# Layer 2 of the DLRM tower recomputed with units on partitions, the final dot product moved to TensorE, and one combined output store

A Trainium2 kernel in raw Bass, reviewed for correctness before it was run.

## The reference

~~~python
import numpy as np
import jax
import jax.numpy as jnp
def _softmax(x, axis=-1):
    return jax.nn.softmax(x, axis=axis)
def _gelu(x):
    return jax.nn.gelu(x, approximate=True)
def _silu(x):
    return jax.nn.silu(x)
def _sigmoid(x):
    return jax.nn.sigmoid(x)
def _layernorm(x, axis=-1, eps=1e-05):
    m = jnp.mean(x, axis=axis, keepdims=True)
    v = jnp.var(x, axis=axis, keepdims=True)
    return (x - m) / jnp.sqrt(v + eps)
def _scatter_add(tgt, idx, src, axis=0):
    return tgt.at[idx].add(src)
def _segment_sum(src, seg, n):
    return jax.ops.segment_sum(src, seg, n)
kernel_name = 'mk_dlrm_tower_d1_rec_r8_f61194'
def setup_inputs(seed: int=0):
    np.random.seed(seed)
    _w = jnp.asarray
    def _rec_inputs():
        import jax
        import jax.numpy as jnp
        _tk = jax.random.key(seed)
        ids = jnp.stack([jax.random.randint(jax.random.fold_in(_tk, 200 + f), (512,), 0, v, jnp.int32) for f, v in enumerate([1250, 1250, 1250, 1250, 1000, 1250, 1000, 125000, 1000, 1250, 1250, 1000, 12500, 12500, 1000, 1000, 1000, 1000, 1000, 1000, 1250, 12500, 1250, 1000, 1000, 1000])], axis=1)
        tbl_0 = 0.05 * jax.random.normal(jax.random.fold_in(_tk, 500 + 0), (1250, 128), jnp.float32)
        tbl_1 = 0.05 * jax.random.normal(jax.random.fold_in(_tk, 500 + 1), (1250, 128), jnp.float32)
        tbl_2 = 0.05 * jax.random.normal(jax.random.fold_in(_tk, 500 + 2), (1250, 128), jnp.float32)
        tbl_3 = 0.05 * jax.random.normal(jax.random.fold_in(_tk, 500 + 3), (1250, 128), jnp.float32)
        tbl_4 = 0.05 * jax.random.normal(jax.random.fold_in(_tk, 500 + 4), (1000, 128), jnp.float32)
        tbl_5 = 0.05 * jax.random.normal(jax.random.fold_in(_tk, 500 + 5), (1250, 128), jnp.float32)
        tbl_6 = 0.05 * jax.random.normal(jax.random.fold_in(_tk, 500 + 6), (1000, 128), jnp.float32)
        tbl_7 = 0.05 * jax.random.normal(jax.random.fold_in(_tk, 500 + 7), (125000, 128), jnp.float32)
        tbl_8 = 0.05 * jax.random.normal(jax.random.fold_in(_tk, 500 + 8), (1000, 128), jnp.float32)
        tbl_9 = 0.05 * jax.random.normal(jax.random.fold_in(_tk, 500 + 9), (1250, 128), jnp.float32)
        tbl_10 = 0.05 * jax.random.normal(jax.random.fold_in(_tk, 500 + 10), (1250, 128), jnp.float32)
        tbl_11 = 0.05 * jax.random.normal(jax.random.fold_in(_tk, 500 + 11), (1000, 128), jnp.float32)
        tbl_12 = 0.05 * jax.random.normal(jax.random.fold_in(_tk, 500 + 12), (12500, 128), jnp.float32)
        tbl_13 = 0.05 * jax.random.normal(jax.random.fold_in(_tk, 500 + 13), (12500, 128), jnp.float32)
        tbl_14 = 0.05 * jax.random.normal(jax.random.fold_in(_tk, 500 + 14), (1000, 128), jnp.float32)
        tbl_15 = 0.05 * jax.random.normal(jax.random.fold_in(_tk, 500 + 15), (1000, 128), jnp.float32)
        tbl_16 = 0.05 * jax.random.normal(jax.random.fold_in(_tk, 500 + 16), (1000, 128), jnp.float32)
        tbl_17 = 0.05 * jax.random.normal(jax.random.fold_in(_tk, 500 + 17), (1000, 128), jnp.float32)
        tbl_18 = 0.05 * jax.random.normal(jax.random.fold_in(_tk, 500 + 18), (1000, 128), jnp.float32)
        tbl_19 = 0.05 * jax.random.normal(jax.random.fold_in(_tk, 500 + 19), (1000, 128), jnp.float32)
        tbl_20 = 0.05 * jax.random.normal(jax.random.fold_in(_tk, 500 + 20), (1250, 128), jnp.float32)
        tbl_21 = 0.05 * jax.random.normal(jax.random.fold_in(_tk, 500 + 21), (12500, 128), jnp.float32)
        tbl_22 = 0.05 * jax.random.normal(jax.random.fold_in(_tk, 500 + 22), (1250, 128), jnp.float32)
        tbl_23 = 0.05 * jax.random.normal(jax.random.fold_in(_tk, 500 + 23), (1000, 128), jnp.float32)
        tbl_24 = 0.05 * jax.random.normal(jax.random.fold_in(_tk, 500 + 24), (1000, 128), jnp.float32)
        tbl_25 = 0.05 * jax.random.normal(jax.random.fold_in(_tk, 500 + 25), (1000, 128), jnp.float32)
        _rk = jax.random.fold_in(_tk, 7)
        r_bottom_output = -0.000520686 + 1.00062 * jax.random.normal(jax.random.fold_in(_rk, 101), (512, 128), jnp.float32)
        W_top1 = 0.0456912 * jax.random.normal(jax.random.fold_in(_tk, 801), (479, 512), jnp.float32)
        W_top2 = 0.0441942 * jax.random.normal(jax.random.fold_in(_tk, 802), (512, 256), jnp.float32)
        W_top3 = 0.0625 * jax.random.normal(jax.random.fold_in(_tk, 803), (256, 1), jnp.float32)
        b_top1 = jnp.zeros((512,), jnp.float32)
        b_top2 = jnp.zeros((256,), jnp.float32)
        return (r_bottom_output, ids, tbl_0, tbl_1, tbl_2, tbl_3, tbl_4, tbl_5, tbl_6, tbl_7, tbl_8, tbl_9, tbl_10, tbl_11, tbl_12, tbl_13, tbl_14, tbl_15, tbl_16, tbl_17, tbl_18, tbl_19, tbl_20, tbl_21, tbl_22, tbl_23, tbl_24, tbl_25, W_top1, b_top1, W_top2, b_top2, W_top3)
    r_bottom_output, ids, tbl_0, tbl_1, tbl_2, tbl_3, tbl_4, tbl_5, tbl_6, tbl_7, tbl_8, tbl_9, tbl_10, tbl_11, tbl_12, tbl_13, tbl_14, tbl_15, tbl_16, tbl_17, tbl_18, tbl_19, tbl_20, tbl_21, tbl_22, tbl_23, tbl_24, tbl_25, W_top1, b_top1, W_top2, b_top2, W_top3 = _rec_inputs()
    def _L0_rec_setup():
        import jax, jax.numpy as jnp
        import numpy as np
        NUM_FEATURES = 27
        _TRIU_I, _TRIU_J = np.triu_indices(NUM_FEATURES, k=1)
        key = jax.random.key(seed)
        k1, k2 = jax.random.split(key)
        bottom_output = jax.random.normal(k1, (2048, 128), dtype=jnp.float32)
        embeddings = jax.random.normal(k2, (2048, 26, 128), dtype=jnp.float32)
        return {'bottom_output': bottom_output, 'embeddings': embeddings}
    _L0_rec_all = _L0_rec_setup()
    _L0_rec_in = {k: v for k, v in _L0_rec_all.items() if k in ()}
    del _L0_rec_all
    return {'r_bottom_output': r_bottom_output, 'ids': ids, 'tbl_0': tbl_0, 'tbl_1': tbl_1, 'tbl_2': tbl_2, 'tbl_3': tbl_3, 'tbl_4': tbl_4, 'tbl_5': tbl_5, 'tbl_6': tbl_6, 'tbl_7': tbl_7, 'tbl_8': tbl_8, 'tbl_9': tbl_9, 'tbl_10': tbl_10, 'tbl_11': tbl_11, 'tbl_12': tbl_12, 'tbl_13': tbl_13, 'tbl_14': tbl_14, 'tbl_15': tbl_15, 'tbl_16': tbl_16, 'tbl_17': tbl_17, 'tbl_18': tbl_18, 'tbl_19': tbl_19, 'tbl_20': tbl_20, 'tbl_21': tbl_21, 'tbl_22': tbl_22, 'tbl_23': tbl_23, 'tbl_24': tbl_24, 'tbl_25': tbl_25, 'W_top1': W_top1, 'b_top1': b_top1, 'W_top2': W_top2, 'b_top2': b_top2, 'W_top3': W_top3}
def reference(r_bottom_output, ids, tbl_0, tbl_1, tbl_2, tbl_3, tbl_4, tbl_5, tbl_6, tbl_7, tbl_8, tbl_9, tbl_10, tbl_11, tbl_12, tbl_13, tbl_14, tbl_15, tbl_16, tbl_17, tbl_18, tbl_19, tbl_20, tbl_21, tbl_22, tbl_23, tbl_24, tbl_25, W_top1, b_top1, W_top2, b_top2, W_top3):
    import jax
    import jax.numpy as jnp
    def _L0_rec_ref(bottom_output, embeddings):
        import jax, jax.numpy as jnp
        import numpy as np
        NUM_FEATURES = 27
        _TRIU_I, _TRIU_J = np.triu_indices(NUM_FEATURES, k=1)
        all_emb = jnp.concatenate([bottom_output[:, None, :], embeddings], axis=1)
        gram = jnp.einsum('bfd,bgd->bfg', all_emb, all_emb)
        return gram[:, _TRIU_I, _TRIU_J]
    e = jnp.stack([tbl_0[ids[:, 0]], tbl_1[ids[:, 1]], tbl_2[ids[:, 2]], tbl_3[ids[:, 3]], tbl_4[ids[:, 4]], tbl_5[ids[:, 5]], tbl_6[ids[:, 6]], tbl_7[ids[:, 7]], tbl_8[ids[:, 8]], tbl_9[ids[:, 9]], tbl_10[ids[:, 10]], tbl_11[ids[:, 11]], tbl_12[ids[:, 12]], tbl_13[ids[:, 13]], tbl_14[ids[:, 14]], tbl_15[ids[:, 15]], tbl_16[ids[:, 16]], tbl_17[ids[:, 17]], tbl_18[ids[:, 18]], tbl_19[ids[:, 19]], tbl_20[ids[:, 20]], tbl_21[ids[:, 21]], tbl_22[ids[:, 22]], tbl_23[ids[:, 23]], tbl_24[ids[:, 24]], tbl_25[ids[:, 25]]], axis=1)
    z = _L0_rec_ref(r_bottom_output, e)
    z = z.reshape(z.shape[0], -1)
    h = jnp.concatenate([z, r_bottom_output], axis=1)
    h = jnp.maximum(h @ W_top1 + b_top1, 0.0)
    h = jnp.maximum(h @ W_top2 + b_top2, 0.0)
    y = h @ W_top3
    return y
_drawn_inputs = setup_inputs
def setup_inputs(seed=0):
    import zlib
    import numpy as np
    out = dict(_drawn_inputs(seed))
    spreads = {'b_top1': (0.0, 0.1), 'b_top2': (0.0, 0.1)}
    factors = {}
    for name, (base, spread) in spreads.items():
        noise = np.random.default_rng([zlib.crc32(name.encode()), seed]).standard_normal(out[name].shape)
        drawn = base * np.exp(spread * noise) if base else spread * noise
        out[name] = jnp.asarray(drawn.astype(out[name].dtype))
    for name, factor in factors.items():
        out[name] = (out[name] * factor).astype(out[name].dtype)
    return out
~~~

## The kernel before

This version passed the check below.

~~~python
from contextlib import ExitStack
import concourse.bass as bass
from concourse import mybir
P = 128
B = 512
D = 128
FIELDS = 26
FEATS = FIELDS + 1
TILES = B // P
QUAD = 32
QUADS = P // QUAD
ONEHOT = [4, 6, 8, 11, 14, 15, 16, 17, 18]
GATHERED = [f for f in range(FIELDS) if f not in ONEHOT]
NH = len(ONEHOT)
NG = len(GATHERED)
LOOKED = 1 + NH
FEATURE_OF_SLOT = [0] + [1 + f for f in ONEHOT + GATHERED]
ROWS = 1000
OH_P = 125
OH_J = ROWS // OH_P
WHOLE = OH_P // 16 * 16
HALF = OH_J * D // 2
DELTAS = FEATS // 2
PAIRS = FEATS * DELTAS
ZCH = 3
PAIR_CHUNKS = [[0], [1, 2]]
ZI = FEATS // ZCH
ZK = ZI * DELTAS
H1 = 512
H2 = 256
N1 = H1 // P
GROUP_SIZES = [4, 4, 4, 3, 2]
GROUPS = [list(range(sum(GROUP_SIZES[:g]), sum(GROUP_SIZES[:g + 1]))) for g in range(len(GROUP_SIZES))]
HALVES = 2
PER_BANK = QUAD // HALVES
WEIGHT_LOADS = 6
RAW_BUFS = 3
SPLIT_BUFS = 3
EMB_BUFS = 3
WARM_UP = 22
ALU = mybir.AluOpType
ACT = mybir.ActivationFunctionType
F32 = mybir.dt.float32
F32R = mybir.dt.float32r
I32 = mybir.dt.int32
U32 = mybir.dt.uint32
def work_order():
    steps = [("warm", 0), ("ids", 0), ("onehot", 0), ("prepare", 0), ("ids", 1), ("prepare", 1)]
    between = {0: [("bottom", 0), ("bottom_out", 0)], 1: [("turn", 0, 0)], 2: [("turn", 0, 1)], 3: [("turn", 0, 2)],
               4: [("turn", 0, 3)], 5: [("turn", 0, 4), ("turn", 1, 0)], 7: [("turn", 1, 1)],
               8: [("turn", 1, 2), ("turn", 1, 3)]}
    for n in range(NH):
        steps.append(("product", n))
        if n + 1 < NH:
            steps.append(("onehot", n + 1))
        if n + 2 < NH:
            steps += [("ids", n + 2), ("prepare", n + 2)]
        steps.append(("product_out", n))
        steps += between.get(n, [])
    return steps + [
        ("base", 0, 0), ("gram", 0, 0), ("turn", 1, 4), ("gram", 0, 1), ("relayout", 0), ("turn", 2, 0), ("pack", 0),
        ("gram", 1, 0), ("pairs", 0, 0), ("pairs", 0, 1), ("base", 0, 1), ("turn", 2, 1),
        ("gram", 1, 1), ("relayout", 1), ("pack", 1),
        ("layer1", 0, 0), ("layer1", 0, 1), ("turn", 2, 2), ("pairs", 1, 0), ("layer2", 0), ("sum", 0),
        ("pairs", 1, 1), ("turn", 2, 3), ("base", 1, 1), ("base", 1, 0), ("turn", 2, 4),
        ("layer1", 1, 0), ("layer1", 1, 1),
        ("gram", 2, 0), ("turn", 3, 0), ("gram", 2, 1), ("relayout", 2),
        ("layer2", 1), ("pack", 2), ("sum", 1), ("turn", 3, 1), ("base", 2, 1), ("pairs", 2, 0), ("turn", 3, 2),
        ("base", 2, 0), ("pairs", 2, 1), ("base", 3, 0),
        ("layer1", 2, 0), ("turn", 3, 3), ("layer1", 2, 1), ("turn", 3, 4), ("base", 3, 1),
        ("gram", 3, 0), ("gram", 3, 1), ("relayout", 3), ("pack", 3), ("layer2", 2),
        ("pairs", 3, 0), ("pairs", 3, 1), ("sum", 2),
        ("layer1", 3, 0), ("layer1", 3, 1), ("layer2", 3), ("sum", 3)]
def dlrm_tower(nc, x, out):
    with ExitStack() as ctx:
        def sb(name, shape, dt=F32):
            return ctx.enter_context(nc.sbuf_tensor(name, shape, dt))
        def sem(name):
            return ctx.enter_context(nc.semaphore(name))
        idx = sb("idx", [P, TILES, FIELDS], I32)
        ids_bc = sb("ids_bc", [P, 2, B], I32)
        ids_rel = sb("ids_rel", [P, 2, B])
        emb = sb("emb", [P, EMB_BUFS, NG, D])
        bottom = sb("bottom", [P, TILES, D])
        bottom_t = sb("bottom_t", [D, B])
        feat = sb("feat", [D, B, QUAD])
        table = sb("table", [P, RAW_BUFS, OH_J * D])
        table_hi = sb("table_hi", [P, SPLIT_BUFS, OH_J * D], F32R)
        table_lo = sb("table_lo", [P, SPLIT_BUFS, OH_J * D], F32R)
        onehot = sb("onehot", [P, OH_J, B], F32R)
        minus_row = sb("minus_row", [P, 1])
        row_copy = sb("row_copy", [P, 1])
        ident = sb("ident", [P, P])
        z = sb("z", [P, FEATS + DELTAS, QUAD])
        pairs = sb("pairs", [P, ZCH, ZI, DELTAS])
        z_t = sb("z_t", [P, ZCH * P])
        w1 = sb("w1", [P, ZCH + 1, H1])
        w2 = sb("w2", [P, N1, H2])
        w3 = sb("w3", [P, H2])
        b1 = sb("b1", [P, N1])
        b2 = sb("b2", [P, H2])
        h1 = sb("h1", [P, N1, P])
        ones = sb("ones", [1, P])
        h2 = sb("h2", [P, H2])
        weighted = sb("weighted", [P, H2])
        y = sb("y", [P, TILES])
        turn = ctx.enter_context(nc.psum_tensor("turn", [P, 2, 512], F32))
        gps = ctx.enter_context(nc.psum_tensor("gps", [P, 2, 2, 512], F32))
        mps = ctx.enter_context(nc.psum_tensor("mps", [P, 2, 512], F32))
        idx_in = [sem(f"idx_in{i}") for i in range(2)]
        bottom_in = sem("bottom_in")
        ids_in = [sem(f"ids_in{i}") for i in range(2)]
        table_in = [sem(f"table_in{i}") for i in range(RAW_BUFS)]
        w_in = sem("w_in")
        gathered = [[sem(f"gathered{t}_{g}") for g in range(len(GROUPS))] for t in range(TILES)]
        minus_row_ready = sem("minus_row_ready")
        ident_zero = sem("ident_zero")
        ident_ready = sem("ident_ready")
        pad_zero = sem("pad_zero")
        bottom_turned = sem("bottom_turned")
        ids_ready = sem("ids_ready")
        hi_first_half = sem("hi_first_half")
        hi_ready = sem("hi_ready")
        lo_first_half = sem("lo_first_half")
        lo_ready = sem("lo_ready")
        onehot_ready = sem("onehot_ready")
        onehot_used = sem("onehot_used")
        product_done = sem("product_done")
        product_out = sem("product_out")
        turned = sem("turned")
        turn_free = [sem(f"turn_free{i}") for i in range(2)]
        gram_done = sem("gram_done")
        z_ready = sem("z_ready")
        z_all_ready = sem("z_all_ready")
        pairs_act = sem("pairs_act")
        pairs_dve = sem("pairs_dve")
        z_turned = sem("z_turned")
        l1_done = sem("l1_done")
        h1_act = sem("h1_act")
        h1_dve = sem("h1_dve")
        l2_done = sem("l2_done")
        ones_ready = sem("ones_ready")
        h2_biased = sem("h2_biased")
        y_ready = sem("y_ready")
        out_done = sem("out_done")
        steps = work_order()
        turn_use = {step: u for u, step in enumerate(s for s in steps if s[0] in ("bottom", "turn", "pairs"))}
        turn_count = {step: n + 1 for n, step in enumerate(s for s in steps if s[0] == "turn")}
        def groups_until(t):
            return max(n for step, n in turn_count.items() if step[1] == t)
        def mlp_bank(t, bank):
            return gps[:, (t + 1) % 2, bank, :] if t == TILES - 1 else mps[:, bank, :]
        def turn_bank(step):
            return turn_use[step] % 2
        def gram_rows(t, rows):
            return gps[:, t % 2, :, :].rearrange("p h (r g) -> p g h r", g=QUAD)[:, 0:rows]
        def zdiag(c):
            whole = z[:, :, :]
            return bass.AP(tensor=whole.tensor, offset=whole.offset + ZI * c * (QUAD + 1) + QUAD,
                           ap=[list(whole.ap[0]), [QUAD + 1, ZI], [QUAD, DELTAS]])
        block = ctx.enter_context(nc.Block())
        @block.sync
        def _(sp):
            def load_ids(n):
                if n >= 2:
                    sp.wait_ge(ids_ready, n - 1)
                sp.dma_start(ids_bc[:, n % 2, :], x["ids_by_slot"][n:n + 1, :].partition_broadcast(P)
                             ).then_inc(ids_in[n % 2], 16)
            def buffer_free(n):
                if n >= RAW_BUFS:
                    sp.wait_ge(lo_ready, n - RAW_BUFS + 1)
            sp.dma_start(idx[:, 0, :], x["ids"][0:P, :]).then_inc(idx_in[0], 16)
            for n in range(NH):
                buffer_free(n)
                src = x[f"tbl_{ONEHOT[n]}"].rearrange("(p j) d -> p (j d)", j=OH_J)
                sp.dma_start(table[0:WHOLE, n % RAW_BUFS, :], src[0:WHOLE]).then_inc(table_in[n % RAW_BUFS], 16)
                sp.dma_start(table[WHOLE:OH_P, n % RAW_BUFS, :], src[WHOLE:OH_P]
                             ).then_inc(table_in[n % RAW_BUFS], 16)
                if n + 1 < NH:
                    load_ids(n + 1)
                if n == 1:
                    sp.dma_start(bottom[:, :, :], x["r_bottom_output"].rearrange("(t p) d -> p t d", p=P)
                                 ).then_inc(bottom_in, 16)
                    sp.dma_start(idx[:, 1:TILES, :], x["ids"][P:B, :].rearrange("(t p) f -> p t f", p=P)
                                 ).then_inc(idx_in[1], 16)
            sp.dma_start(w1[0:ZK, 0:ZCH, :], x["W1_pairs"].rearrange("(c k) n -> k c n", k=ZK)).then_inc(w_in, 16)
            sp.dma_start(w1[:, ZCH, :], x["W1_bottom"]).then_inc(w_in, 16)
            sp.dma_start(w2[:, :, :], x["W_top2"].rearrange("(c k) n -> k c n", k=P)).then_inc(w_in, 16)
            sp.dma_start(w3[:, :], x["W3_row"].partition_broadcast(P)).then_inc(w_in, 16)
            sp.dma_start(b1[:, :], x["b1_cols"]).then_inc(w_in, 16)
            sp.dma_start(b2[:, :], x["b2_row"].partition_broadcast(P)).then_inc(w_in, 16)
            for t in range(TILES):
                sp.wait_ge(y_ready, t + 1)
                sp.dma_start(out[t * P:(t + 1) * P, :].rearrange("(r s) o -> s r o", s=QUADS), y[:, t:t + 1],
                             allow_slow_non_contiguous=True).then_inc(out_done, 16)
            sp.wait_ge(out_done, 16 * TILES)
        @block.gpsimd
        def _(pool):
            nc.gpsimd.iota(minus_row[:, :], [[1, 1]], base=0, channel_multiplier=-OH_J,
                           allow_small_or_imprecise_dtypes=True).then_inc(minus_row_ready, 1)
            nc.gpsimd.memset(ident[:, :], 0.0).then_inc(ident_zero, 1)
            pool.wait_ge(ident_zero, 1)
            nc.gpsimd.affine_select(out=ident[:, :], in_=ident[:, :], compare_op=ALU.not_equal, fill=1.0, base=0,
                                    pattern=[[-1, P]], channel_multiplier=1).then_inc(ident_ready, 1)
            for t in range(TILES):
                if t < 2:
                    pool.wait_ge(idx_in[t], 16)
                for g, members in enumerate(GROUPS):
                    if t >= EMB_BUFS:
                        pool.wait_ge(turned, turn_count[("turn", t - EMB_BUFS, g)])
                    for m in members:
                        f = GATHERED[m]
                        nc.gpsimd.indirect_dma_start(
                            emb[:, t % EMB_BUFS, m, :], None, x[f"tbl_{f}"],
                            bass.IndirectOffsetOnAxis(ap=idx[:, t, f:f + 1].bitcast(U32), axis=0),
                        ).then_inc(gathered[t][g], 16)
        @block.scalar
        def _(act):
            act.dma_start(ids_bc[:, 0, :], x["ids_by_slot"][0:1, :].partition_broadcast(P)).then_inc(ids_in[0], 16)
            act.wait_ge(minus_row_ready, 1)
            nc.scalar.activation(row_copy[:, :], minus_row[:, :], ACT.Identity)
            for step in steps:
                kind, t = step[:2]
                if kind == "bottom_out":
                    act.wait_ge(bottom_turned, 1)
                    nc.scalar.copy(bottom_t[:, :].rearrange("d (t s r) -> d t s r", s=QUADS, r=QUAD),
                                   turn[:, 0, :].rearrange("d (t r s) -> d t s r", s=QUADS, r=QUAD))
                    nc.scalar.copy(feat[:, :, 0], turn[:, 0, :]).then_inc(turn_free[0], 1)
                elif kind == "ids":
                    act.wait_ge(ids_in[t % 2], 16 * (t // 2 + 1))
                    if t >= 2:
                        act.wait_ge(onehot_ready, (t - 1) * OH_J)
                    nc.scalar.activation(ids_rel[:, t % 2, :], ids_bc[:, t % 2, :], ACT.Identity,
                                         bias=minus_row[:, 0:1]).then_inc(ids_ready, 1)
                elif kind == "prepare":
                    act.wait_ge(table_in[t % RAW_BUFS], 32 * (t // RAW_BUFS + 1))
                    if t >= SPLIT_BUFS:
                        act.wait_ge(product_done, t - SPLIT_BUFS + 1)
                    if t == 0:
                        nc.scalar.copy(table_hi[0:OH_P, 0, 0:HALF], table[0:OH_P, 0, 0:HALF]).then_inc(hi_first_half, 1)
                    part = slice(HALF if t == 0 else 0, OH_J * D)
                    nc.scalar.copy(table_hi[0:OH_P, t % SPLIT_BUFS, part], table[0:OH_P, t % RAW_BUFS, part]
                                   ).then_inc(hi_ready, 1)
                elif kind == "product_out":
                    act.wait_ge(product_done, t + 1)
                    nc.scalar.copy(feat[:, :, 1 + t], gps[:, t % 2, 0, :]).then_inc(product_out, 1)
                elif kind == "turn":
                    act.wait_ge(turned, turn_count[step])
                    members = GROUPS[step[2]]
                    m0 = LOOKED + members[0]
                    nc.scalar.copy(feat[:, t * P:(t + 1) * P, m0:m0 + len(members)],
                                   turn[:, turn_bank(step), 0:len(members) * P].rearrange("d (m b) -> d b m", b=P)
                                   ).then_inc(turn_free[turn_bank(step)], 1)
                elif kind == "pack":
                    if t >= 1:
                        act.wait_ge(z_turned, 2 * t)
                    act.wait_ge(z_ready, t + 1)
                    nc.scalar.copy(pairs[:, 0, :, :], zdiag(0)).then_inc(pairs_act, 1)
                    act.wait_ge(z_all_ready, t + 1)
                    nc.scalar.copy(pairs[:, 1, :, :], zdiag(1)).then_inc(pairs_act, 1)
                elif kind == "layer1" and step[2] == 0:
                    act.wait_ge(w_in, 16 * WEIGHT_LOADS)
                    act.wait_ge(l1_done, 2 * t + 1)
                    for m in (0, 1):
                        last = nc.scalar.activation(h1[:, m, :], mlp_bank(t, 1)[:, m * P:(m + 1) * P], ACT.Relu,
                                                    bias=b1[:, m:m + 1])
                    last.then_inc(h1_act, 1)
        @block.vector
        def _(dve):
            nc.vector.memset(feat[:, :, FEATS:QUAD], 0.0).then_inc(pad_zero, 1)
            nc.vector.memset(ones[:, :], 1.0).then_inc(ones_ready, 1)
            for step in steps:
                kind, t = step[:2]
                if kind == "prepare":
                    dve.wait_ge(hi_ready, t + 1)
                    if t == 0:
                        dve.wait_ge(hi_first_half, 1)
                        nc.vector.tensor_tensor(table_lo[0:OH_P, 0, 0:HALF], table[0:OH_P, 0, 0:HALF],
                                                table_hi[0:OH_P, 0, 0:HALF].bitcast(F32), ALU.subtract
                                                ).then_inc(lo_first_half, 1)
                    part = slice(HALF if t == 0 else 0, OH_J * D)
                    nc.vector.tensor_tensor(table_lo[0:OH_P, t % SPLIT_BUFS, part], table[0:OH_P, t % RAW_BUFS, part],
                                            table_hi[0:OH_P, t % SPLIT_BUFS, part].bitcast(F32), ALU.subtract
                                            ).then_inc(lo_ready, 1)
                elif kind == "onehot":
                    dve.wait_ge(ids_ready, t + 1)
                    for j in range(OH_J):
                        if t >= 1 and j < OH_J - 1:
                            dve.wait_ge(onehot_used, (t - 1) * (OH_J - 1) + j + 1)
                        elif t >= 1:
                            dve.wait_ge(product_done, t)
                        nc.vector.tensor_scalar(onehot[0:OH_P, j, :], ids_rel[0:OH_P, t % 2, :], float(j), None,
                                                ALU.is_equal).then_inc(onehot_ready, 1)
                elif kind == "relayout":
                    dve.wait_ge(gram_done, t + 1)
                    if t >= 1:
                        dve.wait_ge(pairs_act, 2 * t)
                        dve.wait_ge(pairs_dve, t)
                    nc.vector.transpose(z[:, 0:FEATS, :].rearrange("p g (h r) -> p g h r", h=HALVES),
                                        gram_rows(t, FEATS)).then_inc(z_ready, 1)
                    nc.vector.transpose(z[:, FEATS:FEATS + DELTAS, :].rearrange("p g (h r) -> p g h r", h=HALVES),
                                        gram_rows(t, DELTAS)).then_inc(z_all_ready, 1)
                elif kind == "pack":
                    dve.wait_ge(z_all_ready, t + 1)
                    if t >= 1:
                        dve.wait_ge(z_turned, 2 * t)
                    nc.vector.tensor_copy(pairs[:, 2, :, :], zdiag(2)).then_inc(pairs_dve, 1)
                elif kind == "pairs":
                    if t >= 1:
                        dve.wait_ge(l1_done, 2 * t)
                    dve.wait_ge(z_turned, 2 * t + step[2] + 1)
                    chunks = PAIR_CHUNKS[step[2]]
                    nc.vector.tensor_copy(z_t[0:ZK, chunks[0] * P:(chunks[-1] + 1) * P],
                                          turn[0:ZK, turn_bank(step), 0:len(chunks) * P]
                                          ).then_inc(turn_free[turn_bank(step)], 1)
                elif kind == "layer1" and step[2] == 1:
                    dve.wait_ge(w_in, 16 * WEIGHT_LOADS)
                    dve.wait_ge(l1_done, 2 * t + 2)
                    for m in (2, 3):
                        nc.vector.tensor_scalar(h1[:, m, :], mlp_bank(t, 0)[:, (m - 2) * P:(m - 1) * P],
                                                b1[:, m:m + 1], 0.0, ALU.add, ALU.max).then_inc(h1_dve, 1)
                elif kind == "sum":
                    dve.wait_ge(l2_done, t + 1)
                    if t >= 1:
                        dve.wait_ge(y_ready, t)
                    sums = mlp_bank(t, 1)[:, 2 * P:2 * P + H2]
                    if t < TILES - 1:
                        nc.vector.tensor_tensor(h2[:, :], sums, b2[:, :], ALU.add).then_inc(h2_biased, 1)
                        dve.wait_ge(h2_biased, t + 1)
                    nc.vector.scalar_tensor_tensor(out=weighted[:, :], in0=h2[:, :] if t < TILES - 1 else sums,
                                                   scalar=0.0, in1=w3[:, :], op0=ALU.max, op1=ALU.mult,
                                                   accum_out=y[:, t:t + 1]).then_inc(y_ready, 1)
        @block.tensor
        def _(pe):
            def turn_bank_free(step):
                u = turn_use[step]
                if u >= 2:
                    pe.wait_ge(turn_free[u % 2], u // 2)
                return u % 2
            def turn_result_read(step):
                pe.wait_ge(turn_free[turn_use[step] % 2], turn_use[step] // 2 + 1)
            for step in steps:
                kind, t = step[:2]
                if kind == "warm":
                    pe.wait_ge(ident_ready, 1)
                    for _ in range(WARM_UP):
                        nc.tensor.transpose(turn[:, 1, 0:P], ident[:, :], ident[:, :])
                elif kind == "bottom":
                    pe.wait_ge(bottom_in, 16)
                    for tile in range(TILES):
                        last = nc.tensor.transpose(turn[:, 0, tile * P:(tile + 1) * P], bottom[:, tile, :],
                                                   ident[:, :])
                    last.then_inc(bottom_turned, 1)
                elif kind == "product":
                    if t >= 2:
                        pe.wait_ge(product_out, t - 1)
                    if t == 0:
                        pe.wait_ge(hi_first_half, 1)
                    else:
                        pe.wait_ge(hi_ready, t + 1)
                    passes = [(j, part) for part in (0, 1) for j in range(OH_J)] if t == 0 else \
                        [(j, part) for j in range(OH_J) for part in (0, 1)]
                    for i, (j, part) in enumerate(passes):
                        if t == 0 and (j, part) == (OH_J // 2, 0):
                            pe.wait_ge(hi_ready, 1)
                        if t == 0 and (j, part) == (0, 1):
                            pe.wait_ge(lo_first_half, 1)
                        if (j, part) == ((OH_J // 2, 1) if t == 0 else (0, 1)):
                            pe.wait_ge(lo_ready, t + 1)
                        if part == 0:
                            pe.wait_ge(onehot_ready, t * OH_J + j + 1)
                        mm = nc.tensor.matmul(gps[:, t % 2, 0, :],
                                              (table_hi, table_lo)[part][0:OH_P, t % SPLIT_BUFS, j * D:(j + 1) * D],
                                              onehot[0:OH_P, j, :], start=(i == 0), stop=(i == 2 * OH_J - 1))
                        if part == 1:
                            mm.then_inc(onehot_used if j < OH_J - 1 else product_done, 1)
                elif kind == "turn":
                    g = step[2]
                    bank = turn_bank_free(step)
                    pe.wait_ge(gathered[t][g], 16 * len(GROUPS[g]))
                    for i, m in enumerate(GROUPS[g]):
                        last = nc.tensor.transpose(turn[:, bank, i * P:(i + 1) * P], emb[:, t % EMB_BUFS, m, :],
                                                   ident[:, :])
                    last.then_inc(turned, 1)
                elif kind == "gram":
                    c = step[2]
                    if c == 0:
                        for step_before in list(turn_count)[groups_until(t) - 2:groups_until(t)]:
                            turn_result_read(step_before)
                    if t == 0 and c == 0:
                        pe.wait_ge(pad_zero, 1)
                        pe.wait_ge(product_out, NH)
                    if c == 0 and t >= 2:
                        pe.wait_ge(z_all_ready, t - 1)
                    for i in range(PER_BANK):
                        for s in range(QUADS):
                            b = t * P + (c * PER_BANK + i) * QUADS + s
                            last = nc.tensor.matmul(gps[QUAD * s:QUAD * (s + 1), t % 2, c, i * QUAD:(i + 1) * QUAD],
                                                    feat[:, b, :], feat[:, b, :], start=True, stop=True)
                    if c == HALVES - 1:
                        last.then_inc(gram_done, 1)
                elif kind == "base":
                    half = step[2]
                    if t == 0:
                        pe.wait_ge(w_in, 16 * WEIGHT_LOADS)
                        pe.wait_ge(ones_ready, 1)
                    elif t == TILES - 1:
                        pe.wait_ge(z_all_ready, t)
                    elif half == 0:
                        pe.wait_ge(h2_biased, t)
                    else:
                        pe.wait_ge(h1_dve, 2 * t)
                    if half == 0 and t == TILES - 1:
                        nc.tensor.matmul(mlp_bank(t, 1)[:, 2 * P:2 * P + H2], ones[:, :], b2[0:1, :], start=True,
                                         stop=False, skip_group_check=True)
                    for m in (2 * half, 2 * half + 1):
                        nc.tensor.matmul(mlp_bank(t, 1 - half)[:, m % 2 * P:(m % 2 + 1) * P],
                                         w1[:, ZCH, m * P:(m + 1) * P], bottom_t[:, t * P:(t + 1) * P],
                                         start=(m == (2 if t == TILES - 1 else 2 * half)), stop=False,
                                         skip_group_check=True)
                elif kind == "pairs":
                    bank = turn_bank_free(step)
                    pe.wait_ge(pairs_act, 2 * t + step[2] + 1)
                    if step[2] == 1:
                        pe.wait_ge(pairs_dve, t + 1)
                    for i, c in enumerate(PAIR_CHUNKS[step[2]]):
                        last = nc.tensor.transpose(turn[0:ZK, bank, i * P:(i + 1) * P],
                                                   pairs[:, c, :, :].rearrange("p i d -> p (i d)"), ident[:, :])
                    last.then_inc(z_turned, 1)
                elif kind == "layer1":
                    turn_result_read(("pairs", t, 0))
                    for part in range(len(PAIR_CHUNKS)):
                        if part == 1:
                            turn_result_read(("pairs", t, 1))
                        for m in (2 * step[2], 2 * step[2] + 1):
                            for c in PAIR_CHUNKS[part]:
                                last = nc.tensor.matmul(mlp_bank(t, 1 - m // 2)[:, m % 2 * P:(m % 2 + 1) * P],
                                                        w1[0:ZK, c, m * P:(m + 1) * P], z_t[0:ZK, c * P:(c + 1) * P],
                                                        start=False, stop=(c == ZCH - 1), skip_group_check=True)
                    last.then_inc(l1_done, 1)
                elif kind == "layer2":
                    pe.wait_ge(h1_act, t + 1)
                    for c in range(N1):
                        if c >= 2:
                            pe.wait_ge(h1_dve, 2 * t + c - 1)
                        last = nc.tensor.matmul(mlp_bank(t, 1)[:, 2 * P:2 * P + H2], h1[:, c, :], w2[:, c, :],
                                                start=(c == 0 and t < TILES - 1), stop=(c == N1 - 1),
                                                skip_group_check=True)
                    last.then_inc(l2_done, 1)
def pair_rows():
    rows = []
    for i in range(FEATS):
        for delta in range(1, DELTAS + 1):
            a, b = sorted((FEATURE_OF_SLOT[i], FEATURE_OF_SLOT[(i + delta) % FEATS]))
            rows.append(a * FEATS - a * (a + 1) // 2 + b - a - 1)
    return rows
def kernel(**inputs):
    import numpy as np
    import concourse.bacc as bacc
    from concourse.bass_utils import run_bass_kernel_spmd
    given = {name: np.asarray(a) for name, a in inputs.items()}
    w1 = given["W_top1"]
    sent = {name: given[name] for name in ["r_bottom_output", "ids", "W_top2"] + [f"tbl_{f}" for f in range(FIELDS)]}
    sent["ids_by_slot"] = given["ids"].T[ONEHOT]
    sent["W1_pairs"] = w1[pair_rows()]
    sent["W1_bottom"] = w1[PAIRS:]
    sent["b1_cols"] = given["b_top1"].reshape(N1, P).T
    sent["b2_row"] = given["b_top2"].reshape(1, H2)
    sent["W3_row"] = given["W_top3"].reshape(1, H2)
    nc = bacc.Bacc("TRN2", target_bir_lowering=False, num_devices=1)
    arrays, args = {}, {}
    for name, a in sent.items():
        a = np.ascontiguousarray(a)
        arrays[f"in_{name}_dram"] = a
        args[name] = nc.dram_tensor(f"in_{name}_dram", a.shape, mybir.dt.from_np(a.dtype), kind="ExternalInput").ap()
    out = nc.dram_tensor("out_0_dram", (B, 1), F32, kind="ExternalOutput").ap()
    dlrm_tower(nc, args, out)
    r = run_bass_kernel_spmd(nc, [arrays], core_ids=[0])
    return r.results[0]["out_0_dram"]
~~~

## The change

Layer 2 is computed transposed, so that its 256 units lie on partitions in two halves, one per MLP bank. The bias and ReLU then become one fused instruction per half, ScalarE and VectorE taking one each. The last layer becomes two accumulating matmuls of `w3` against `h2` into a shared `turn` bank, and ScalarE copies that row into `y` in batch order. Four small strided stores become one contiguous 512-element store, and the broadcast loads of `b2` and `w3`, the `ones` row and the `weighted` buffer go away.

~~~diff
--- before.py
+++ after.py
@@ -33,8 +33,9 @@
 GROUPS = [list(range(sum(GROUP_SIZES[:g]), sum(GROUP_SIZES[:g + 1]))) for g in range(len(GROUP_SIZES))]
 HALVES = 2
 PER_BANK = QUAD // HALVES
 WEIGHT_LOADS = 6
+N2 = H2 // P
 RAW_BUFS = 3
 SPLIT_BUFS = 3
 EMB_BUFS = 3
 WARM_UP = 22
@@ -61,17 +62,17 @@
         ("base", 0, 0), ("gram", 0, 0), ("turn", 1, 4), ("gram", 0, 1), ("relayout", 0), ("turn", 2, 0), ("pack", 0),
         ("gram", 1, 0), ("pairs", 0, 0), ("pairs", 0, 1), ("base", 0, 1), ("turn", 2, 1),
         ("gram", 1, 1), ("relayout", 1), ("pack", 1),
         ("layer1", 0, 0), ("layer1", 0, 1), ("turn", 2, 2), ("pairs", 1, 0), ("layer2", 0), ("sum", 0),
-        ("pairs", 1, 1), ("turn", 2, 3), ("base", 1, 1), ("base", 1, 0), ("turn", 2, 4),
+        ("pairs", 1, 1), ("turn", 2, 3), ("base", 1, 0), ("base", 1, 1), ("dot", 0), ("turn", 2, 4),
         ("layer1", 1, 0), ("layer1", 1, 1),
         ("gram", 2, 0), ("turn", 3, 0), ("gram", 2, 1), ("relayout", 2),
-        ("layer2", 1), ("pack", 2), ("sum", 1), ("turn", 3, 1), ("base", 2, 1), ("pairs", 2, 0), ("turn", 3, 2),
-        ("base", 2, 0), ("pairs", 2, 1), ("base", 3, 0),
+        ("layer2", 1), ("pack", 2), ("sum", 1), ("turn", 3, 1), ("base", 2, 0), ("pairs", 2, 0), ("turn", 3, 2),
+        ("base", 2, 1), ("pairs", 2, 1), ("dot", 1), ("base", 3, 0),
         ("layer1", 2, 0), ("turn", 3, 3), ("layer1", 2, 1), ("turn", 3, 4), ("base", 3, 1),
         ("gram", 3, 0), ("gram", 3, 1), ("relayout", 3), ("pack", 3), ("layer2", 2),
-        ("pairs", 3, 0), ("pairs", 3, 1), ("sum", 2),
-        ("layer1", 3, 0), ("layer1", 3, 1), ("layer2", 3), ("sum", 3)]
+        ("pairs", 3, 0), ("pairs", 3, 1), ("sum", 2), ("dot", 2),
+        ("layer1", 3, 0), ("layer1", 3, 1), ("layer2", 3), ("sum", 3), ("dot", 3)]
 def dlrm_tower(nc, x, out):
     with ExitStack() as ctx:
         def sb(name, shape, dt=F32):
             return ctx.enter_context(nc.sbuf_tensor(name, shape, dt))
@@ -95,16 +96,14 @@
         pairs = sb("pairs", [P, ZCH, ZI, DELTAS])
         z_t = sb("z_t", [P, ZCH * P])
         w1 = sb("w1", [P, ZCH + 1, H1])
         w2 = sb("w2", [P, N1, H2])
-        w3 = sb("w3", [P, H2])
+        w3 = sb("w3", [P, N2])
         b1 = sb("b1", [P, N1])
-        b2 = sb("b2", [P, H2])
+        b2 = sb("b2", [P, N2])
         h1 = sb("h1", [P, N1, P])
-        ones = sb("ones", [1, P])
-        h2 = sb("h2", [P, H2])
-        weighted = sb("weighted", [P, H2])
-        y = sb("y", [P, TILES])
+        h2 = sb("h2", [P, N2, P])
+        y = sb("y", [1, B])
         turn = ctx.enter_context(nc.psum_tensor("turn", [P, 2, 512], F32))
         gps = ctx.enter_context(nc.psum_tensor("gps", [P, 2, 2, 512], F32))
         mps = ctx.enter_context(nc.psum_tensor("mps", [P, 2, 512], F32))
         idx_in = [sem(f"idx_in{i}") for i in range(2)]
@@ -138,14 +137,15 @@
         l1_done = sem("l1_done")
         h1_act = sem("h1_act")
         h1_dve = sem("h1_dve")
         l2_done = sem("l2_done")
-        ones_ready = sem("ones_ready")
-        h2_biased = sem("h2_biased")
+        h2_act = sem("h2_act")
+        h2_dve = sem("h2_dve")
+        dot_done = sem("dot_done")
         y_ready = sem("y_ready")
         out_done = sem("out_done")
         steps = work_order()
-        turn_use = {step: u for u, step in enumerate(s for s in steps if s[0] in ("bottom", "turn", "pairs"))}
+        turn_use = {step: u for u, step in enumerate(s for s in steps if s[0] in ("bottom", "turn", "pairs", "dot"))}
         turn_count = {step: n + 1 for n, step in enumerate(s for s in steps if s[0] == "turn")}
         def groups_until(t):
             return max(n for step, n in turn_count.items() if step[1] == t)
         def mlp_bank(t, bank):
@@ -185,16 +185,14 @@
                                  ).then_inc(idx_in[1], 16)
             sp.dma_start(w1[0:ZK, 0:ZCH, :], x["W1_pairs"].rearrange("(c k) n -> k c n", k=ZK)).then_inc(w_in, 16)
             sp.dma_start(w1[:, ZCH, :], x["W1_bottom"]).then_inc(w_in, 16)
             sp.dma_start(w2[:, :, :], x["W_top2"].rearrange("(c k) n -> k c n", k=P)).then_inc(w_in, 16)
-            sp.dma_start(w3[:, :], x["W3_row"].partition_broadcast(P)).then_inc(w_in, 16)
+            sp.dma_start(w3[:, :], x["W3_cols"]).then_inc(w_in, 16)
             sp.dma_start(b1[:, :], x["b1_cols"]).then_inc(w_in, 16)
-            sp.dma_start(b2[:, :], x["b2_row"].partition_broadcast(P)).then_inc(w_in, 16)
-            for t in range(TILES):
-                sp.wait_ge(y_ready, t + 1)
-                sp.dma_start(out[t * P:(t + 1) * P, :].rearrange("(r s) o -> s r o", s=QUADS), y[:, t:t + 1],
-                             allow_slow_non_contiguous=True).then_inc(out_done, 16)
-            sp.wait_ge(out_done, 16 * TILES)
+            sp.dma_start(b2[:, :], x["b2_cols"]).then_inc(w_in, 16)
+            sp.wait_ge(y_ready, TILES)
+            sp.dma_start(out.rearrange("b o -> o b"), y[:, :]).then_inc(out_done, 16)
+            sp.wait_ge(out_done, 16)
         @block.gpsimd
         def _(pool):
             nc.gpsimd.iota(minus_row[:, :], [[1, 1]], base=0, channel_multiplier=-OH_J,
                            allow_small_or_imprecise_dtypes=True).then_inc(minus_row_ready, 1)
@@ -264,12 +262,20 @@
                     for m in (0, 1):
                         last = nc.scalar.activation(h1[:, m, :], mlp_bank(t, 1)[:, m * P:(m + 1) * P], ACT.Relu,
                                                     bias=b1[:, m:m + 1])
                     last.then_inc(h1_act, 1)
+                elif kind == "sum":
+                    act.wait_ge(l2_done, 2 * t + 1)
+                    nc.scalar.activation(h2[:, 0, :], mlp_bank(t, 1)[:, 2 * P:3 * P], ACT.Relu, bias=b2[:, 0:1]
+                                         ).then_inc(h2_act, 1)
+                elif kind == "dot":
+                    act.wait_ge(dot_done, t + 1)
+                    nc.scalar.copy(y[:, t * P:(t + 1) * P].rearrange("o (r s) -> o s r", s=QUADS),
+                                   turn[0:1, turn_bank(step), 0:P].rearrange("o (s r) -> o s r", s=QUADS)
+                                   ).then_inc(y_ready, 1)
         @block.vector
         def _(dve):
             nc.vector.memset(feat[:, :, FEATS:QUAD], 0.0).then_inc(pad_zero, 1)
-            nc.vector.memset(ones[:, :], 1.0).then_inc(ones_ready, 1)
             for step in steps:
                 kind, t = step[:2]
                 if kind == "prepare":
                     dve.wait_ge(hi_ready, t + 1)
@@ -319,18 +325,11 @@
                     for m in (2, 3):
                         nc.vector.tensor_scalar(h1[:, m, :], mlp_bank(t, 0)[:, (m - 2) * P:(m - 1) * P],
                                                 b1[:, m:m + 1], 0.0, ALU.add, ALU.max).then_inc(h1_dve, 1)
                 elif kind == "sum":
-                    dve.wait_ge(l2_done, t + 1)
-                    if t >= 1:
-                        dve.wait_ge(y_ready, t)
-                    sums = mlp_bank(t, 1)[:, 2 * P:2 * P + H2]
-                    if t < TILES - 1:
-                        nc.vector.tensor_tensor(h2[:, :], sums, b2[:, :], ALU.add).then_inc(h2_biased, 1)
-                        dve.wait_ge(h2_biased, t + 1)
-                    nc.vector.scalar_tensor_tensor(out=weighted[:, :], in0=h2[:, :] if t < TILES - 1 else sums,
-                                                   scalar=0.0, in1=w3[:, :], op0=ALU.max, op1=ALU.mult,
-                                                   accum_out=y[:, t:t + 1]).then_inc(y_ready, 1)
+                    dve.wait_ge(l2_done, 2 * t + 2)
+                    nc.vector.tensor_scalar(h2[:, 1, :], mlp_bank(t, 0)[:, 2 * P:3 * P], b2[:, 1:2], 0.0,
+                                            ALU.add, ALU.max).then_inc(h2_dve, 1)
         @block.tensor
         def _(pe):
             def turn_bank_free(step):
                 u = turn_use[step]
@@ -402,22 +401,18 @@
                 elif kind == "base":
                     half = step[2]
                     if t == 0:
                         pe.wait_ge(w_in, 16 * WEIGHT_LOADS)
-                        pe.wait_ge(ones_ready, 1)
                     elif t == TILES - 1:
                         pe.wait_ge(z_all_ready, t)
                     elif half == 0:
-                        pe.wait_ge(h2_biased, t)
+                        pe.wait_ge(h2_act, t)
                     else:
-                        pe.wait_ge(h1_dve, 2 * t)
-                    if half == 0 and t == TILES - 1:
-                        nc.tensor.matmul(mlp_bank(t, 1)[:, 2 * P:2 * P + H2], ones[:, :], b2[0:1, :], start=True,
-                                         stop=False, skip_group_check=True)
+                        pe.wait_ge(h2_dve, t)
                     for m in (2 * half, 2 * half + 1):
                         nc.tensor.matmul(mlp_bank(t, 1 - half)[:, m % 2 * P:(m % 2 + 1) * P],
                                          w1[:, ZCH, m * P:(m + 1) * P], bottom_t[:, t * P:(t + 1) * P],
-                                         start=(m == (2 if t == TILES - 1 else 2 * half)), stop=False,
+                                         start=(m == 2 * half), stop=False,
                                          skip_group_check=True)
                 elif kind == "pairs":
                     bank = turn_bank_free(step)
                     pe.wait_ge(pairs_act, 2 * t + step[2] + 1)
@@ -439,15 +434,24 @@
                                                         start=False, stop=(c == ZCH - 1), skip_group_check=True)
                     last.then_inc(l1_done, 1)
                 elif kind == "layer2":
                     pe.wait_ge(h1_act, t + 1)
-                    for c in range(N1):
-                        if c >= 2:
-                            pe.wait_ge(h1_dve, 2 * t + c - 1)
-                        last = nc.tensor.matmul(mlp_bank(t, 1)[:, 2 * P:2 * P + H2], h1[:, c, :], w2[:, c, :],
-                                                start=(c == 0 and t < TILES - 1), stop=(c == N1 - 1),
-                                                skip_group_check=True)
-                    last.then_inc(l2_done, 1)
+                    for m in range(N2):
+                        for c in range(N1):
+                            if m == 0 and c >= 2:
+                                pe.wait_ge(h1_dve, 2 * t + c - 1)
+                            last = nc.tensor.matmul(mlp_bank(t, 1 - m)[:, 2 * P:3 * P], w2[:, c, m * P:(m + 1) * P],
+                                                    h1[:, c, :], start=(c == 0), stop=(c == N1 - 1),
+                                                    skip_group_check=True)
+                        last.then_inc(l2_done, 1)
+                elif kind == "dot":
+                    bank = turn_bank_free(step)
+                    pe.wait_ge(h2_act, t + 1)
+                    pe.wait_ge(h2_dve, t + 1)
+                    for m in range(N2):
+                        last = nc.tensor.matmul(turn[0:1, bank, 0:P], w3[:, m:m + 1], h2[:, m, :], start=(m == 0),
+                                                stop=(m == N2 - 1))
+                    last.then_inc(dot_done, 1)
 def pair_rows():
     rows = []
     for i in range(FEATS):
         for delta in range(1, DELTAS + 1):
@@ -464,10 +468,10 @@
     sent["ids_by_slot"] = given["ids"].T[ONEHOT]
     sent["W1_pairs"] = w1[pair_rows()]
     sent["W1_bottom"] = w1[PAIRS:]
     sent["b1_cols"] = given["b_top1"].reshape(N1, P).T
-    sent["b2_row"] = given["b_top2"].reshape(1, H2)
-    sent["W3_row"] = given["W_top3"].reshape(1, H2)
+    sent["b2_cols"] = given["b_top2"].reshape(N2, P).T
+    sent["W3_cols"] = given["W_top3"].reshape(N2, P).T
     nc = bacc.Bacc("TRN2", target_bir_lowering=False, num_devices=1)
     arrays, args = {}, {}
     for name, a in sent.items():
         a = np.ascontiguousarray(a)
~~~

## The check

The check is the build for the chip, then a run in the instruction-level simulator with its race detector on. The run must end, and the outputs must be finite and agree with the reference within bounds. The ways it can end:

A. it passes
B. a data race: two accesses to the same memory (SBUF, PSUM or DRAM) that nothing orders, a PSUM bank conflict among them
C. a semaphore race: a wait that different increments can meet, or an increment or clear that is not ordered with a wait and can change what the wait sees
D. deadlock or hang: instructions wait on each other for ever, whether the build finds the cycle, the simulator stops, or the run times out
E. NaN or inf turns up in an output or on the way
F. wrong values: finite, but they differ from the reference by more than the check allows
G. a read of memory that was never written or still holds another tile's data, or an access out of bounds
H. the build refuses the kernel: no space, an operand or instruction that the hardware rules do not allow, or a check of the builder such as low-precision accumulation
I. the chip stops the program with an error

## The review, before the run

**The `turn` banks and `turn_free` (least trust).** `turn_use` now numbers the `dot` steps with `bottom`, `turn` and `pairs`. PE claims a bank with `pe.wait_ge(turn_free[u % 2], u // 2)`, so every numbered use must add one to its bank's `turn_free`.
- `bottom_out`, `turn` and `pairs` each do so.
- The reader of `dot` is `nc.scalar.copy(y[:, ...], turn[0:1, turn_bank(step), 0:P]...)`, which ends in `.then_inc(y_ready, 1)`. It is the only consumer, and no other line raises `turn_free` for a dot.

Counting the uses in program order:
- The `between` steps give bottom 0, turn(0,0..4) 1–5 and turn(1,0..3) 6–9.
- Then come turn(1,4) 10, turn(2,0) 11, pairs(0,0) 12, pairs(0,1) 13, turn(2,1) 14, turn(2,2) 15, pairs(1,0) 16, pairs(1,1) 17 and turn(2,3) 18.
- Then dot(0) 19, turn(2,4) 20 and turn(3,0) 21.

dot(0) needs `turn_free[1]` ≥ 9. Uses 1, 3, …, 17 supply exactly 9, so it runs. turn(2,4) needs `turn_free[0]` ≥ 10, supplied by uses 0 to 18.

turn(3,0) needs `turn_free[1]` ≥ 10. Its tenth predecessor on that bank is dot(0), so the count stays at 9. Later increments all come from results that PE has yet to produce behind this wait.

PE therefore stops between gram(2,0) and gram(2,1).
- ScalarE waits on `turned` for turn(3,0).
- VectorE waits on `gram_done` ≥ 3 at relayout 2.
- SP waits for `y_ready` ≥ 4 while it holds 1.

Nothing can release them.

**Earlier waits.** layer1(1) asks for pairs(1,0), `turn_free[0]` ≥ 9, and pairs(1,1), `turn_free[1]` ≥ 9. gram(2,0) asks for `turn_free[0]` ≥ 10 and 11. All are met, so the stop is at turn(3,0).

**MLP banks.**
- Layer 2 half 0 writes bank 1 after `h1_act` ≥ t+1. Half 1 writes bank 0 after half 0 has waited for `h1_dve` up to 2t+2. Neither write overlaps the layer 1 readers.
- `l2_done` rises twice per tile, in PE order. ScalarE waits for 2t+1 and VectorE for 2t+2, which match the two halves.
- base(t,0) rewrites bank 1 after `h2_act` ≥ t, and base(t,1) rewrites bank 0 after `h2_dve` ≥ t. Each waits for the engine that read that bank, so there is no bank conflict.
- base(3,·) uses `gps[:, 0]` and waits for `z_all_ready` ≥ 3, the end of relayout 2.

**Accumulation flags.** `start=(m == 2 * half)` clears the bank's written bits, and the second column block then overwrites. Layer 2's `start` clears the bits again only after that bank's layer 1 sums are complete. This is sound.

**SBUF reuse.** dot(t) waits for both `h2_act` and `h2_dve` before reading `h2`. The next writes to `h2` wait on `l2_done` of the following tile, which PE reaches after dot(t). `h1` is protected in the same way by `l1_done`.

**Weights.** Six loads still feed `w_in`. PE waits for all six at base(0), and ScalarE and VectorE wait at layer1(0), so `b2` and `w3` are written before use.

**Layout.** `w2[:, c, m*P:(m+1)*P]` as stationary operand against `h1[:, c, :]` gives units on partitions, matching `b2_cols` and `W3_cols`. Columns run (s r), matching the order in `bottom_t`, and the copy into `y` stores them as (r s). `out.rearrange("b o -> o b")` is a contiguous row.

**Build.** The dot output is one partition by 128 fp32 columns, inside one bank. No shape or space problem appears, as `y` takes only 2 KiB per partition.

A: 2%, B: 1%, C: 2%, D: 92%, E: 0%, F: 1%, G: 0%, H: 2%, I: 0%

Forecast: D

## The result

The version deadlocked.

~~~text
DeadlockException: Deadlock detected!
simulate(): machine quiescent with 6 timeline(s) still parked — deadlock:
  core 0 I-101: parked on SemWait { wait: SyncWait { sync_type: semaphore, id: 159, ant_name: Some("y_ready"), wait_mode: sem_ge_imm, wait_value: Some(4), wait_reg: None }, receive_overhead_ns: 0 }
  core 0 I-1491: parked on SemWait { wait: SyncWait { sync_type: semaphore, id: 145, ant_name: Some("turn_free1"), wait_mode: sem_ge_imm, wait_value: Some(10), wait_reg: None }, receive_overhead_ns: 12 }
  core 0 I-1834: parked on SemWait { wait: SyncWait { sync_type: semaphore, id: 96, ant_name: Some("barrier_Pool_Activation_PE_DVE_SP_gather"), wait_mode: sem_ge_imm, wait_value: Some(4), wait_reg: None }, receive_overhead_ns: 8 }
  core 0 I-450: parked on SemWait { wait: SyncWait { sync_type: semaphore, id: 143, ant_name: Some("turned"), wait_mode: sem_ge_imm, wait_value: Some(16), wait_reg: None }, receive_overhead_ns: 8 }
  core 0 I-452: parked on DeviceAcquire { device: Engine { engine: Activation, component: WAIT_STAGE }, role: OTHER, parts: DeviceParts { mask: 65535, mode: 0 } }
  core 0 I-692: parked on SemWait { wait: SyncWait { sync_type: semaphore, id: 146, ant_name: Some("gram_done"), wait_mode: sem_ge_imm, wait_value: Some(3), wait_reg: None }, receive_overhead_ns: 11 }
  Core 0: ACT waits for PE, PE waits for ACT.
  Core 0: ACT is stuck at I-450 (TensorCopy, kernel.py:249): turned (Sem143) is 15 and must be >= 16. PE I-1495 (Matmult, kernel.py:381) would add 1, but comes 4 instructions after I-1491, where PE is stuck; 4 more instructions would add to it.
  Core 0: PE is stuck at I-1491 (EventSemaphore, just before kernel.py:381): turn_free1 (Sem145) is 9 and must be >= 10. ACT I-450 (TensorCopy, kernel.py:249) would add 1, but ACT is stuck at it; 4 more instructions would add to it.
  Core 0: SP is stuck at I-101 (DMACopy, kernel.py:193): y_ready (Sem159) is 1 and must be >= 4. ACT I-463 (TensorCopy, kernel.py:272) would add 1, but comes 7 instructions after I-450, where ACT is stuck; 2 more instructions would add to it.
  Core 0: DVE is stuck at I-692 (EventSemaphore, just before kernel.py:305): gram_done (Sem146) is 2 and must be >= 3. PE I-1559 (Matmult, kernel.py:397) would add 1, but comes 68 instructions after I-1491, where PE is stuck; 1 more instruction would add to it.
[cut]
~~~

## The repair

A later version passed the same check. Against the failing version:

~~~diff
--- before.py
+++ after.py
@@ -141,7 +141,6 @@
         h2_act = sem("h2_act")
         h2_dve = sem("h2_dve")
         dot_done = sem("dot_done")
-        y_ready = sem("y_ready")
         out_done = sem("out_done")
         steps = work_order()
         turn_use = {step: u for u, step in enumerate(s for s in steps if s[0] in ("bottom", "turn", "pairs", "dot"))}
@@ -189,7 +188,8 @@
             sp.dma_start(w3[:, :], x["W3_cols"]).then_inc(w_in, 16)
             sp.dma_start(b1[:, :], x["b1_cols"]).then_inc(w_in, 16)
             sp.dma_start(b2[:, :], x["b2_cols"]).then_inc(w_in, 16)
-            sp.wait_ge(y_ready, TILES)
+            for bank in range(2):
+                sp.wait_ge(turn_free[bank], sum(u % 2 == bank for u in turn_use.values()))
             sp.dma_start(out.rearrange("b o -> o b"), y[:, :]).then_inc(out_done, 16)
             sp.wait_ge(out_done, 16)
         @block.gpsimd
@@ -271,7 +271,7 @@
                     act.wait_ge(dot_done, t + 1)
                     nc.scalar.copy(y[:, t * P:(t + 1) * P].rearrange("o (r s) -> o s r", s=QUADS),
                                    turn[0:1, turn_bank(step), 0:P].rearrange("o (s r) -> o s r", s=QUADS)
-                                   ).then_inc(y_ready, 1)
+                                   ).then_inc(turn_free[turn_bank(step)], 1)
         @block.vector
         def _(dve):
             nc.vector.memset(feat[:, :, FEATS:QUAD], 0.0).then_inc(pad_zero, 1)
~~~

## Which parts matter

Each of these was run through the same check:

- only the part of the repair at lines 192 to 192 (from `sp.wait_ge(y_ready, TILES)`) of the failing version: deadlocked, as before
- only the part of the repair at lines 274 to 274 (from `).then_inc(y_ready, 1)`) of the failing version: deadlocked, as before
- the repair without its part at lines 144 to 144 (from `y_ready = sem("y_ready")`) of the failing version: passed the check

## Why

The fault is a bank-recycling count with one use that never reports back. The change adds `"dot"` to the kinds that `turn_use` numbers, and the PE code for a dot claims a bank with `turn_bank_free(step)`. That function assumes every earlier use of the bank raised its semaphore once: `pe.wait_ge(turn_free[u % 2], u // 2)`. The only reader of a dot's result is ScalarE's `nc.scalar.copy(y[:, t * P:(t + 1) * P]...)`, and it ends in `.then_inc(y_ready, 1)`. No line raises `turn_free` for a dot.

**Arithmetic.** In `work_order()`, dot(0) is use 19, on bank 1. Before it, the odd uses 1, 3, …, 17 raise `turn_free1` nine times. dot(0) needs 9, so it runs, and its copy takes `y_ready` to 1. turn(2,4) is use 20, on bank 0, where nothing is missing yet. turn(3,0) is use 21 and needs `turn_free1` ≥ 10. The tenth increment should have come from dot(0).

**Code order.** On PE, the wait of turn(3,0), I-1491, stands before its four transposes, and the last of them, I-1495, raises `turned` to 16. On ScalarE, the dot(0) copy is already past, and I-450, the copy for turn(3,0), stands after it and waits for `turned` ≥ 16. So PE waits first for a `turn_free1` increment that dot(0) never made. The next instruction in code order that would raise it is I-450, and I-450 waits for a transpose that PE has not reached. The tool reports this as "ACT waits for PE, PE waits for ACT", with `turn_free1` at 9 of 10 and `turned` at 15 of 16. The "4 more instructions" it lists for `turn_free1` match odd uses 23, 25, 27 and 29. dot(2), use 31, is absent because it too raises only `y_ready`.

The other stops follow. VectorE at relayout 2 needs `gram_done` 3, raised by the last matmul of gram(2,1). That is four transposes plus 64 matmuls, the tool's 68 instructions, after I-1491. SP needs `y_ready` 4 and has 1.

**The repair.** The copy now ends in `.then_inc(turn_free[turn_bank(step)], 1)`. This cures the cause: every numbered use again gives one increment, so `u // 2` is true for turn(3,0) and for all later uses. Alone it deadlocked, because the single increment was moved. Nothing then raises `y_ready`, while SP still has `sp.wait_ge(y_ready, TILES)`. That reason is read from the code; no message for that run is printed.

The second needed part replaces SP's wait with the total number of uses on each bank. There are 33 uses (one bottom, 20 turns, eight pairs, four dots): 17 on bank 0 and 16 on bank 1. Reaching both totals means all four dot copies into `y` are done, so the store stays properly ordered. Alone this part also deadlocked; by the code, the dot still raised `y_ready` and turn(3,0) was still one short.

Deleting `y_ready = sem("y_ready")` has nothing to do with the fault; the repair without that deletion passed.

**Not settled.** I-1834, on the gather barrier, is not attributed to an engine in the text shown. It looks like an engine waiting at the end of the block. Whether the copy could instead raise both semaphores was not run.

## On a chip

It would do harm on a chip: PE would wait for a `turn_free1` value that no reachable instruction supplies, so the kernel would hang until the execution timeout. This rests on the code's counts and on the Trainium skill's "Debugging Trainium Hangs", which names an unsatisfiable set of semaphore waits as a cause of kernel hangs; no chip run is shown.

## The review in hindsight

The review was right in letter and cause. The deciding step was to take the rule in `pe.wait_ge(turn_free[u % 2], u // 2)` literally, as one increment per numbered use, and then ask which consumer of each kind supplies it: "no other line raises `turn_free` for a dot."

Numbering the uses then placed the stop at turn(3,0) with the count at 9 against 10, as the tool reports. It also predicted the states of ScalarE, VectorE and SP correctly, including `y_ready` at 1. Checking that dot(0) itself, turn(2,4), layer1(1) and gram(2,0) are satisfied was needed, because the missing increment does no harm until a wait asks `turn_free1` for a tenth increment.

No step of the review is contradicted by the runs. Its findings on the MLP banks, flags, layout and build agree with the repaired version passing, since the repair leaves those lines alone.

## What to carry to other kernels

When a new kind of work joins a shared, rotating bank whose waits are computed from a use number, check that its reader raises the bank's free semaphore exactly once. Then count to the next claim of the same bank, because the new use itself may run without trouble: here dot(0) completed and the stop came two uses later. If the reader's increment is moved from one semaphore to another, every wait on the old one that counted this increment must be moved or recounted too; either half of this repair alone still deadlocked.
